# A change to a kernel

A Trainium2 kernel in raw Bass. Each change is traced through the code before it is run; then its result is given, and at the end why.

## The inputs

From the reference program:

~~~python
kernel_name = 'mk_seq_postln_d1_jaxref_r4_21fde0'
_drawn_inputs = setup_inputs
def setup_inputs(seed: int=0):
    np.random.seed(seed)
    _w = jnp.asarray
    def _L0_attn_setup():
        import jax, jax.numpy as jnp
        import numpy as np
        D_MODEL = 512
        NUM_HEADS = 16
        HEAD_DIM = D_MODEL // NUM_HEADS
        def _rotary(x, head_dim):
            T = x.shape[-2]
            pos = jnp.arange(T, dtype=jnp.float32)[:, None]
            dim = jnp.arange(head_dim // 2, dtype=jnp.float32)[None, :]
            angle = pos * (1.0 / jnp.power(10000.0, 2.0 * dim / head_dim))
            cos = jnp.cos(angle)
            sin = jnp.sin(angle)
            x1 = x[..., :head_dim // 2]
            x2 = x[..., head_dim // 2:]
            return jnp.concatenate([x1 * cos - x2 * sin, x2 * cos + x1 * sin], axis=-1)
        key = jax.random.key(seed)
        ks = jax.random.split(key, 9)
        B, T, D, H, HD = (2, 512, D_MODEL, NUM_HEADS, HEAD_DIM)
        s = 1.0 / np.sqrt(D)
        return {'x': jax.random.normal(ks[0], (B, T, D), jnp.float32), 'Wq': jax.random.normal(ks[1], (D, D), jnp.float32) * s, 'bq': jnp.zeros((D,), jnp.float32), 'Wk': jax.random.normal(ks[2], (D, HD), jnp.float32) * s, 'bk': jnp.zeros((HD,), jnp.float32), 'Wv': jax.random.normal(ks[3], (D, HD), jnp.float32) * s, 'bv': jnp.zeros((HD,), jnp.float32), 'Wo': jax.random.normal(ks[4], (D, D), jnp.float32) * s, 'bo': jnp.zeros((D,), jnp.float32)}
    _L0_attn_in = _L0_attn_setup()
    def _L0_ffn_setup():
        import jax, jax.numpy as jnp
        import numpy as np
        EPS = 1e-08
        def _quantize(w):
            gamma = jnp.mean(jnp.abs(w))
            return jnp.clip(jnp.round(w / (gamma + EPS)), -1.0, 1.0)
        def _bitlinear(x, w):
            return jnp.matmul(x, _quantize(w).T)
        key = jax.random.key(seed)
        k1, k2, k3, k4 = jax.random.split(key, 4)
        d, h = (512, 1408)
        x = jax.random.normal(k1, (4, 512, d), dtype=jnp.float32)
        w1 = jax.random.normal(k2, (h, d), dtype=jnp.float32)
        w2 = jax.random.normal(k3, (h, d), dtype=jnp.float32)
        w3 = jax.random.normal(k4, (d, h), dtype=jnp.float32)
        return {'x': x, 'w1': w1, 'w2': w2, 'w3': w3}
    _L0_ffn_in = _L0_ffn_setup()
    _d = {'L0_attn_x': _L0_attn_in['x'], 'L0_attn_Wq': _L0_attn_in['Wq'], 'L0_attn_bq': _L0_attn_in['bq'], 'L0_attn_Wk': _L0_attn_in['Wk'], 'L0_attn_bk': _L0_attn_in['bk'], 'L0_attn_Wv': _L0_attn_in['Wv'], 'L0_attn_bv': _L0_attn_in['bv'], 'L0_attn_Wo': _L0_attn_in['Wo'], 'L0_attn_bo': _L0_attn_in['bo'], 'L0_ffn_w1': _L0_ffn_in['w1'], 'L0_ffn_w2': _L0_ffn_in['w2'], 'L0_ffn_w3': _L0_ffn_in['w3']}
    _x0 = _d['L0_attn_x']
    _d['L0_attn_x'] = jax.random.normal(jax.random.fold_in(jax.random.key(seed), 1), (4, 512, 512), dtype=_x0.dtype)
    del _x0
    return _d
def setup_inputs(seed=0):
    import zlib
    import numpy as np
    out = dict(_drawn_inputs(seed))
    spreads = {'L0_attn_bq': (0.0, 0.553),
     'L0_attn_bk': (0.0, 0.764),
     'L0_attn_bv': (0.0, 0.1),
     'L0_attn_bo': (0.0, 0.1)}
    factors = {}
    for name, (base, spread) in spreads.items():
        noise = np.random.default_rng([zlib.crc32(name.encode()), seed]).standard_normal(out[name].shape)
        drawn = base * np.exp(spread * noise) if base else spread * noise
        out[name] = jnp.asarray(drawn.astype(out[name].dtype))
    for name, factor in factors.items():
        out[name] = (out[name] * factor).astype(out[name].dtype)
    return out
~~~

## The kernel

This version passes the check below. Parts that the changes do not touch are left out, as marked.

~~~python
from contextlib import ExitStack
import numpy as np
import concourse.bass as bass
from concourse import mybir
# ... lines 5 to 10 stand in the diff
P = 128
B, T, D, H, F = 4, 512, 512, 16, 1408
HD = D // H
DT = D // P
TT = T // P
HG = H * HD // P
HPG = H // HG
FT = F // P
SCALE = float(HD) ** -0.5
# ... lines 20 to 24 left out
QR = 2
SUMS = 4
PIECES = 4
SR = 3
UNITS = ["q0", "k", "q1", "q2", "q3"]
BESIDE = (["up0", "up1", "up2", "up3", "q2", "up4", "up5", "up6", "q3"]
          + [f"up{f}" for f in range(7, FT)] + ["dn0", "dn1", "dn2", "dn3"])
FIRST_Q_AT = [3, 7]
DOWN_FIRST = 4
DOWN_CUT = 7
ABS_AT = [0, 0, 1, 1, 2, 3, 4, 5, 9, 9, 10, 10]
# ... lines 36 to 41 stand in the diff
    return isinstance(period, int) and period == B
def is_last(period):
    return isinstance(period, int) and period == B - 1
def norm_count(c, ln, t):
    n = (c * 2 + ln) * TT + t
    if isinstance(c, int) and (c, ln, t) == (B - 2, 1, TT - 1):
        n += TT
    elif isinstance(c, int) and (c, ln) == (B - 1, 0):
        n -= 1
    return n + 1
def late_bank(period, use):
    return "a" if use in ("wo0", "wo2", "wo3") else "b"
def bank_uses(bank, period):
# ... lines 55 to 60 stand in the diff
        uses += [use for use in [f"{stage}{t}" for stage in ("wo", "ht") for t in range(TT)]
                 if late_bank(period, use) == bank]
    if not last and bank == "a":
        uses += ["q1"]
    for h in range(H + 1):
        use = BESIDE[h]
        if use[:1] == "q" and bank == "a" and not last:
            uses.append(use)
        elif use[:2] == "up" and not first:
            uses.append(use)
        elif use[:2] == "dn" and not first and (int(use[2:]) % 2 == 0) == (bank == "a"):
# ... lines 72 to 82 stand in the diff
        def sb(name, shape, dt=F32):
            return ctx.enter_context(nc.sbuf_tensor(name, shape, dt))
        def sem(name):
            return ctx.enter_context(nc.semaphore(name))
        wq_sb = sb("wq_sb", [P, DT, D])
        wo_sb = sb("wo_sb", [P, HG, D])
        small_sb = sb("small_sb", [P, 2 * DT * HD + HG + 1])
        q1 = sb("q1", [P, DT * F], F16)
        q2 = sb("q2", [P, DT * F], F16)
        q3 = sb("q3", [P, FT * D], F16)
        b_sb = sb("b_sb", [P, HD + D])
        table_sb = sb("table_sb", [P, 2 * T + 2 * P])
        xT_sb = sb("xT_sb", [P, DT, T])
        late = sb("late", [P, FT * T + 3 * DT * T])
# ... lines 97 to 106 stand in the diff
        sh_sb = sb("sh_sb", [P, 2 * SR])
        sums = sb("sums", [P, H, TT])
        rc = sb("rc", [P, H, TT])
        rexp = sb("rexp", [P, TT, HPG, HD])
        rT = sb("rT", [P, T])
        cx = sb("cx", [P, HG, T])
        stat = sb("stat", [P, 2, TT, 6])
        mv = sb("mv", [P, 2, TT, 2])
        rstd = sb("rstd", [P, 2, TT])
        nhalf = sb("nhalf", [P, 1])
        asum = sb("asum", [P, 3, SUMS])
        atot = sb("atot", [P, 3])
        ones = sb("ones", [P, P])
# ... lines 120 to 124 left out
        wk_sb = small_sb[:, 0:DT * HD].rearrange("p (k d) -> p k d", k=DT)
        wv_sb = small_sb[:, DT * HD:2 * DT * HD].rearrange("p (k d) -> p k d", k=DT)
        bias = small_sb[:, 2 * DT * HD:]
# ... lines 128 to 136 left out
        def bank(name):
# ... lines 138 to 141 left out
        a_ps = bank("a_ps")
        b_ps = bank("b_ps")
        wq0_in = sem("wq0_in")
        wq_in = sem("wq_in")
        small_in = sem("small_in")
# ... lines 147 to 152 left out
        ones_set = sem("ones_set")
# ... lines 154 to 159 left out
        bias_scaled = sem("bias_scaled")
        xT_in = [sem(f"xT_in{n}") for n in range(2)]
        x_in = sem("x_in")
        bo_added = sem("bo_added")
        a_filled = sem("a_filled")
        a_drained = sem("a_drained")
        b_filled = sem("b_filled")
        b_drained = sem("b_drained")
# ... lines 168 to 173 left out
        hi_done = sem("hi_done")
        lo_done = sem("lo_done")
        k_ready = sem("k_ready")
        q_in = [sem(f"q_in{j}") for j in range(HPG)]
        scored = sem("scored")
        maxed = sem("maxed")
        expd = sem("expd")
# ... lines 181 to 192 left out
        h_hi = sem("h_hi")
        h_lo = sem("h_lo")
        gated = sem("gated")
# ... lines 196 to 201 stand in the diff
        def stand(engine):
            engine.sem_inc(stood, 1)
        def ain(b, use):
            return at_use("a", b, use)
        def bin_(b, use):
            return at_use("b", b, use)
        def wide(n):
            return (a_ps, a_filled, a_drained, ain) if n % 2 == 0 else (b_ps, b_filled, b_drained, bin_)
        def late_tile(b, use):
            if is_tail(b):
                ps = (s_ps + t_ps + [c_ps] + s_ps)[TAIL.index(use)]
                return ps, tail_filled, tail_drained, lambda b, use: TAIL.index(use) + 1
            return wide(0) if late_bank(b, use) == "a" else wide(1)
        def score_ring(b):
            return SR + 1 if isinstance(b, int) and b == 0 else SR
        def score_bank(b, n):
# ... lines 218 to 223 stand in the diff
        @block.sync
        def _(sp):
            def stack(b, g):
                sp.wait_ge(hi_done, b * len(UNITS) + UNITS.index(f"q{g}") + 1)
                for j in range(HPG):
                    for r in (0, 2, 1, 3):
# ... lines 230 to 237 stand in the diff
                    sp.dma_start(xT_sb[:, :, :].rearrange("p k t -> p (k t)")[:, cols],
                                 xT[b, :, cols]).then_inc(xT_in[half], 16)
            def store(c, t):
                sp.wait_ge(normed, norm_count(c, 1, t))
                stand(sp)
                sp.dma_start(out[c, t * P:(t + 1) * P, :], h_sb[:, t, :]).then_inc(h_free, 16)
            def period(b):
                first, last = isinstance(b, int) and b == 0, isinstance(b, int) and b == B - 1
                if first:
                    sp.wait_ge(xT_in[1], 16)
                    sp.dma_start(wq_sb[:, :, P:], wq[:, P:].rearrange("(k p) n -> p k n", p=P)).then_inc(wq_in, 16)
                    sp.dma_start(stage[0][:, 0:DT * F // 2], w1[:, 0:DT * F // 2]).then_inc(w_ffn[0], 16)
                stack(b, 0)
                if first:
                    sp.dma_start(stage[0][:, DT * F // 2:], w1[:, DT * F // 2:]).then_inc(w1_rest, 16)
                    sp.dma_start(stage[1], w2).then_inc(w_ffn[1], 16)
                stack(b, 1)
                if first:
                    sp.dma_start(wo_sb[:, :, :], wo.rearrange("(k p) n -> p k n", p=P)).then_inc(wo_in, 16)
                if not first:
                    sp.wait_ge(normed, (b * 2 - 1) * TT)
                    stand(sp)
                    sp.dma_start(xb, x[b, :, :].rearrange("(t p) d -> p t d", p=P)).then_inc(x_in, 16)
                sp.wait_ge(scored, (b * H + HPG) * TT)
                stand(sp)
                stack(b, 2)
                if first:
                    sp.wait_ge(rounded, PIECES)
                    sp.dma_start(stage[2], w3).then_inc(w_ffn[2], 16)
                sp.wait_ge(scored, (b * H + 2 * HPG) * TT)
                stand(sp)
                stack(b, 3)
                if first:
                    sp.wait_ge(rounded, 2 * PIECES)
# ... lines 272 to 277 stand in the diff
                if not first:
                    for t in range(TT):
                        store(b - 1, t)
            load_xT(0)
            period(0)
            with sp.Fori(1, B - 1) as b:
                period(b)
            period(B - 1)
            for t in range(TT):
                store(B - 1, t)
            sp.wait_ge(h_free, (B + 1) * TT * 16)
        @block.gpsimd
        def _(pool):
            pool.memset(ones[:, :], 1.0).then_inc(ones_set, 1)
            pool.memset(nhalf[:, :], -0.5).then_inc(nhalf_set, 1)
            pool.wait_ge(nhalf_set, 1)
            def cosines(b, name):
                u = UNITS.index(name)
                if name == "k":
                    pool.wait_ge(b_drained, bin_(b, "k"))
                else:
                    pool.wait_ge(a_drained, ain(b, name))
                pool.wait_ge(rotated, b * len(UNITS) + u)
                pool.tensor_tensor(rot[:, 0, :], raw[:, u % 2, :], cos_sb, ALU.mult).then_inc(cos_done, 1)
                if isinstance(b, int) and b == 0 and name in POOL_ROTATES:
                    n = b * len(UNITS) + u
                    pool.wait_ge(swapped, n + 1)
                    pool.tensor_tensor(rot[:, 1, :], rot[:, 1, :], sin_sb, ALU.mult).then_inc(sin_done, 1)
                    pool.wait_ge(sin_done, n + 1)
                    pool.wait_ge(cos_done, n + 1)
                    pool.tensor_tensor(rot[:, 1, :], rot[:, 0, :], rot[:, 1, :], ALU.add).then_inc(rotated, 1)
            def round_weight(n, c):
                w, q = piece(stage[n], c, PIECES), piece((q1, q2, q3)[n], c, PIECES)
                steps = 2 * (n * PIECES + c)
                pool.tensor_scalar(w, w, thr[:, n, 0:1], ROUND, ALU.mult, ALU.add).then_inc(pool_step, 1)
# ... lines 313 to 315 left out
                pool.tensor_scalar(q, w, 1.0, -ROUND, ALU.mult, ALU.add).then_inc(rounded, 1)
            def inverse_std(c, ln, t):
# ... lines 318 to 320 left out
                pool.tensor_scalar(rstd[:, ln, t:t + 1], mv[:, ln, t, 1:2], LN_EPS, None,
                                   ALU.add).then_inc(eps_added, 1)
# ... lines 323 to 325 left out
            def period(b):
                first = isinstance(b, int) and b == 0
                cosines(b, "q0")
                cosines(b, "k")
                if not first:
                    for t in range(TT):
                        inverse_std(b - 1, 0, t)
                cosines(b, "q1")
                cosines(b, "q2")
                if first:
                    pool.wait_ge(thr_step, 2)
                    for c in range(PIECES):
                        round_weight(0, c)
                cosines(b, "q3")
                if first:
                    pool.wait_ge(thr_step, 2 * 2)
                    for c in range(PIECES):
                        round_weight(1, c)
                    pool.wait_ge(thr_step, 2 * 3)
                    for c in range(PIECES):
                        round_weight(2, c)
                pool.wait_ge(x_in, (b + 1) * 16)
                for t in range(TT):
                    pool.tensor_tensor(xb[:, t, :], xb[:, t, :], bo_sb, ALU.add).then_inc(bo_added, 1)
                if not first:
                    for t in range(TT - 1 if is_last(b) else TT):
                        inverse_std(b - 1, 1, t)
# ... lines 353 to 364 left out
        def _(act):
            act.dma_start(wq_sb[:, :, 0:P], wq[:, 0:P].rearrange("(k p) n -> p k n", p=P)).then_inc(wq0_in, 16)
            act.dma_start(small_sb[:, :], small).then_inc(small_in, 16)
            act.dma_start(table_sb[:, :], table).then_inc(table_in, 16)
            act.dma_start(b_sb[:, :], b_rows.partition_broadcast(P)).then_inc(b_in, 16)
            def unit(b, name):
# ... lines 371 to 374 left out
                if name == "k":
                    act.wait_ge(b_filled, bin_(b, name))
                    act.activation(raw[:, u % 2, :], b_ps[:, :], ACT.Identity,
                                   bias=bias[:, HG:HG + 1]).then_inc(b_drained, 1)
                else:
                    g = int(name[1:])
                    act.wait_ge(a_filled, ain(b, name))
                    act.activation(raw[:, u % 2, :], a_ps[:, :], ACT.Identity, bias=bias[:, g:g + 1],
                                   scale=-SCALE).then_inc(a_drained, 1)
            def h_high(b, t):
                ps, filled, drained, at = late_tile(b, f"ht{t}")
                act.wait_ge(filled, at(b, f"ht{t}"))
                act.activation(hT[:, 0, :, t * P:(t + 1) * P], ps[:, :].rearrange("p (k t) -> p k t", k=DT),
                               ACT.Copy, scale=H_SCALE).then_inc(h_hi, 1)
            def tanh(b, f):
                act.wait_ge(a_filled, ain(b, f"up{f}"))
                if f and is_tail(b):
                    act.wait_ge(b_drained, bin_(b, f"up{f - 1}"))
                elif f:
                    act.wait_ge(gated, (b - 1) * FT + f)
                act.activation(th[:, :], a_ps[:, :], ACT.Tanh, scale=0.5 / H_SCALE).then_inc(a_drained, 1)
            def g_high(b, f):
                if is_tail(b):
                    act.wait_ge(b_drained, bin_(b, f"up{f}"))
# ... lines 399 to 402 left out
                act.activation(gT[:, 0, f, :], gated_tile(b, f), ACT.Copy).then_inc(g_hi, 1)
            def exps(b, h, t):
                n = h * TT + t
# ... lines 406 to 413 stand in the diff
                if h >= PTR:
                    act.wait_ge(ctx_filled, b * HG + (h - PTR) // HPG + 1)
                act.activation(pt_sb[:, h % PTR, k, :], t_ps[k % 2][:, :], ACT.Copy).then_inc(pt_act, 1)
# ... lines 417 to 424 left out
            def norm_row(b, g):
                act.wait_ge(a_filled, ain(b, f"r{g}"))
                act.wait_ge(ctx_done, b * HG + g)
                act.activation(rT[:, :], a_ps[:, :], ACT.Copy).then_inc(a_drained, 1)
# ... lines 429 to 449 left out
            def heads(b):
                owed = ""
                for h in range(H + 1):
# ... lines 453 to 467 left out
                        exps(b, h, 3)
                    if h % HPG == 0 and 0 < h < H:
                        norm_row(b, h // HPG - 1)
                    if h >= 1:
                        move(b, h - 1, 2)
            def period(b):
                first = isinstance(b, int)
                unit(b, "q0")
                act.wait_ge(kv_filled, 3 * b + 1)
                act.activation(th[:, :], c_ps[:, :], ACT.Copy).then_inc(kv_drained, 1)
                unit(b, "k")
                act.wait_ge(kv_filled, 3 * b + 2)
                act.activation(vp_sb, c_ps[:, :], ACT.Copy).then_inc(kv_drained, 1)
                if not first:
                    h_high(b, 0)
                    h_high(b, 1)
                    h_high(b, 2)
                    exps(b, 0, 0)
                    exps(b, 0, 1)
                    h_high(b, 3)
                unit(b, "q1")
                if not first:
                    exps(b, 0, 2)
                (first_heads if first else heads)(b)
                norm_row(b, HG - 1)
            act.wait_ge(small_in, 16)
            act.activation(bias[:, 0:HG], bias[:, 0:HG], ACT.Copy, scale=-SCALE).then_inc(bias_scaled, 1)
            act.wait_ge(bias_scaled, 1)
            period(0)
            with act.Fori(1, B) as b:
                period(b)
            for t in range(TT):
                h_high(B, t)
            for f in range(FT):
                tanh(B, f)
                g_high(B, f)
        @block.vector
        def _(dve):
            def thresholds(n):
                dve.wait_ge(abs_total, n + 1)
                dve.tensor_reduce(atot[:, n:n + 1], c_ps[:, 0:SUMS], AX.X, ALU.add).then_inc(total_read, 1)
                dve.wait_ge(total_read, n + 1)
                dve.tensor_scalar(thr[:, n, 1:2], atot[:, n:n + 1], 1.0 / (D * F), Q_EPS, ALU.mult,
# ... lines 511 to 516 stand in the diff
                if name == "k":
                    dve.wait_ge(b_drained, bin_(b, "k"))
                else:
                    dve.wait_ge(a_drained, ain(b, name))
                dve.wait_ge(lo_done, n)
                stand(dve)
                dve.stream_shuffle(rot[:, 1, :], raw[:, u % 2, :],
                                   [(i + HD // 2) % HD for i in range(HD)]).then_inc(swapped, 1)
                if isinstance(b, int) and b == 0 and name in POOL_ROTATES:
                    return
                dve.wait_ge(swapped, n + 1)
                dve.tensor_tensor(rot[:, 1, :], rot[:, 1, :], sin_sb, ALU.mult).then_inc(sin_done, 1)
            def rotate(b, name):
                if isinstance(b, int) and b == 0 and name in POOL_ROTATES:
                    return
                n = b * len(UNITS) + UNITS.index(name)
                dve.wait_ge(sin_done, n + 1)
                dve.wait_ge(cos_done, n + 1)
                dve.tensor_tensor(rot[:, 1, :], rot[:, 0, :], rot[:, 1, :], ALU.add).then_inc(rotated, 1)
# ... lines 536 to 555 stand in the diff
                dve.scalar_tensor_tensor(out=hT[:, 1, :, t * P:(t + 1) * P],
                                         in0=ps[:, :].rearrange("p (k t) -> p k t", k=DT), scalar=H_SCALE,
                                         in1=hT[:, 0, :, t * P:(t + 1) * P], op0=ALU.mult,
                                         op1=ALU.subtract).then_inc(drained, 1)
            def gate(b, f):
                dve.wait_ge(b_filled, bin_(b, f"up{f}"))
                dve.wait_ge(a_drained, ain(b, f"up{f}"))
                if is_tail(b):
                    if f >= 2:
                        dve.wait_ge(g_low_done, f - 1)
                    dve.scalar_tensor_tensor(out=raw[:, f % 2, :], in0=th[:, :], scalar=1.0, in1=b_ps[:, :],
                                             op0=ALU.add, op1=ALU.mult).then_inc(b_drained, 1)
                else:
                    dve.scalar_tensor_tensor(out=b_ps[:, :], in0=th[:, :], scalar=1.0, in1=b_ps[:, :],
                                             op0=ALU.add, op1=ALU.mult).then_inc(gated, 1)
            def g_low(b, f):
                dve.wait_ge(g_hi, (b - 1) * FT + f + 1)
                dve.tensor_tensor(gT[:, 1, f, :], gated_tile(b, f), gT[:, 0, f, :], ALU.subtract
                                  ).then_inc(g_low_done if is_tail(b) else b_drained, 1)
# ... lines 575 to 579 left out
            def norm(c, ln, t, src):
                dve.wait_ge(rstd_done, norm_count(c, ln, t))
                to = xb if ln == 0 and is_last(c) else h_sb
                dve.tensor_scalar(to[:, t, :], src[:, t, :], mv[:, ln, t, 0:1], rstd[:, ln, t:t + 1],
                                  ALU.subtract, ALU.mult).then_inc(normed, 1)
            def ffn_out(b, t):
                ps, filled, drained, at = wide(t)
                dve.wait_ge(filled, at(b, f"dn{t}"))
                if is_tail(b):
                    dve.wait_ge(h_free, B * TT * 16)
                dve.scalar_tensor_tensor(out=h_sb[:, t, :], in0=ps[:, :], scalar=1.0 / G_SCALE,
                                         in1=(xb if is_tail(b) else h_sb)[:, t, :],
                                         op0=ALU.mult, op1=ALU.add).then_inc(drained, 1)
            def ffn_stats(b, t):
                ps, filled, drained, at = wide(t)
                dve.wait_ge(drained, at(b, f"dn{t}"))
                stats(b - 1, 1, t, h_sb)
            def attended(b, t):
                ps, filled, drained, at = late_tile(b, f"wo{t}")
                dve.wait_ge(bo_added, (b - 1) * TT + t + 1)
                dve.wait_ge(filled, at(b, f"wo{t}"))
                dve.tensor_tensor(xb[:, t, :], ps[:, :], xb[:, t, :], ALU.add).then_inc(drained, 1)
            def norm_stats(b, t):
                ps, filled, drained, at = late_tile(b, f"wo{t}")
                dve.wait_ge(drained, at(b, f"wo{t}"))
# ... lines 605 to 613 stand in the diff
                    dve.wait_ge(ctx_filled, b * HG + (h - PTR) // HPG + 1)
                dve.tensor_copy(pt_sb[:, h % PTR, k, :], t_ps[k % 2][:, :]).then_inc(pt_dve, 1)
            def reciprocals(b, g):
                dve.wait_ge(expd, b * H * TT + (g + 1) * HPG * TT)
                hs = slice(g * HPG, (g + 1) * HPG)
                dve.wait_ge(rexp_done, b * HG + g)
                dve.reciprocal(rc[:, hs, :], sums[:, hs, :]).then_inc(recip_done, 1)
                dve.wait_ge(recip_done, b * HG + g + 1)
                dve.tensor_copy(rexp[:, :, :, :], rc[:, hs, :].rearrange("p j t -> p t j").unsqueeze(3)
                                .broadcast_to([P, TT, HPG, HD])).then_inc(rexp_done, 1)
            def normalise(b, g):
# ... lines 625 to 630 stand in the diff
                        row_max(b, h, 0)
                        row_max(b, h, 1)
                    if h >= 1:
                        move(b, h - 1, 1)
                    if h - 1 in FIRST_Q_AT:
                        pairs(b, f"q{QR + FIRST_Q_AT.index(h - 1)}")
# ... lines 637 to 646 left out
                    if h - 1 in FIRST_Q_AT:
                        rotate(b, f"q{QR + FIRST_Q_AT.index(h - 1)}")
                    if h - 2 in FIRST_Q_AT:
                        halves(b, f"q{QR + FIRST_Q_AT.index(h - 2)}")
# ... lines 651 to 658 stand in the diff
                owed = ""
                for h in range(H + 1):
                    use = BESIDE[h]
# ... lines 662 to 685 left out
                    if h == 1:
                        halves(b, "q1")
                    if h and BESIDE[h - 1][:2] == "dn":
                        t = int(BESIDE[h - 1][2:])
                        ffn_out(b, t)
                        ffn_stats(b, t)
                        if t and h < H:
# ... lines 693 to 702 stand in the diff
                if first:
                    dve.wait_ge(b_in, 16)
                else:
# ... lines 706 to 708 left out
                if not first:
# ... lines 710 to 777 left out
        def _(pe):
            pe.wait_ge(wq0_in, 16)
            def project_q(b, g, tiles=range(DT)):
                if tiles[0] == 0:
                    pe.wait_ge(a_drained, ain(b, f"q{g}") - 1)
                for k in tiles:
                    mm = pe.matmul(a_ps[:, :], wq_sb[:, k, g * P:(g + 1) * P], xT_sb[:, k, :],
# ... lines 785 to 790 stand in the diff
                if not is_tail(b):
                    pe.wait_ge(drained, at(b, f"ht{t}") - 1)
                for k in range(DT):
                    mm = pe.transpose(ps[:, k * P:(k + 1) * P],
                                      (xb if is_tail(b) else h_sb)[:, t, k * P:(k + 1) * P], id_sb)
                mm.then_inc(filled, 1)
            def project_out(b, t):
                ps, filled, drained, at = late_tile(b, f"wo{t}")
                if not is_tail(b):
                    pe.wait_ge(drained, at(b, f"wo{t}") - 1)
                for g in range(HG):
                    if t == 0:
                        pe.wait_ge(ctx_done, (b - 1) * HG + g + 1)
                    mm = pe.matmul(ps[:, :], cx[:, g, t * P:(t + 1) * P], wo_sb[:, g, :],
                                   start=(g == 0), stop=(g == HG - 1))
                mm.then_inc(filled, 1)
            def up(b, f, half):
                ps, filled, drained, at = wide(half)
                w = (q1v, q2v)[half]
                if f == 0 and half == 0 and not is_tail(b):
                    pe.wait_ge(b_drained, bin_(b, "ht3"))
                pe.wait_ge(drained, at(b, f"up{f}") - 1)
# ... lines 813 to 825 left out
                mm.then_inc(filled, 1)
            def down(b, t, tiles=range(FT)):
                ps, filled, drained, at = wide(t)
                if tiles[0] == 0:
                    pe.wait_ge(drained, at(b, f"dn{t}") - 1)
                    pe.wait_ge(rounded, 3 * PIECES)
                for f in tiles:
                    if t == 0 and is_tail(b):
                        pe.wait_ge(g_low_done, f + 1)
                    elif t == 0:
                        pe.wait_ge(b_drained, bin_(b, f"up{f}"))
# ... lines 837 to 883 left out
            def turn_sums(b, g):
# ... lines 885 to 889 left out
                mm.then_inc(a_filled, 1)
            def context(b, g):
# ... lines 892 to 895 left out
                pe.wait_ge(ctx_done, b * HG + g)
# ... lines 897 to 903 left out
            def total(n):
                pe.wait_ge(abs_summed, (n + 1) * SUMS)
                pe.wait_ge(ctx_done, n)
                if n == 0:
                    pe.wait_ge(ones_set, 1)
                    pe.wait_ge(kv_drained, 3)
                pe.matmul(c_ps[:, 0:SUMS], ones[:, :], asum[:, n, :], start=True, stop=True).then_inc(abs_total, 1)
# ... lines 911 to 914 left out
            def first_heads(b):
                for h in range(H + 1):
# ... lines 917 to 931 left out
                    if h < H:
                        part_of_q(b, h, 1)
                    if h % HPG == 0 and h:
# ... lines 935 to 940 stand in the diff
                    if 0 < h < H:
                        score(b, h, 0)
                        score(b, h, 1)
# ... lines 944 to 959 left out
                    if use[:2] == "dn":
                        down(b, int(use[2:]), range(DOWN_FIRST, FT if h < H else LAST_CUT if is_last(b) else DOWN_CUT))
                    if h >= 1:
                        turn(b, h - 1, 2)
# ... lines 964 to 976 stand in the diff
                    project_q(b, 1, [0, 1])
                    pe.wait_ge(table_in, 16)
                    keys(b)
                    value_parts(b)
                    project_q(b, 1, [2, 3])
                else:
                    pe.wait_ge(xT_in[0], (b + 1) * 16)
                    pe.wait_ge(xT_in[1], (b + 1) * 16)
                    project_q(b, 0)
                    key_parts(b)
                    project_out(b, 0)
                    keys(b)
                    value_parts(b)
                    project_out(b, 1)
                    project_out(b, 2)
                    turn_h(b, 0)
                    score(b, 0, 0)
                    project_out(b, 3)
                    turn_h(b, 1)
                    score(b, 0, 1)
                    score(b, 0, 2)
                    project_q(b, 1, [0, 1])
                    turn_h(b, 2)
                    project_q(b, 1, [2, 3])
                    turn_h(b, 3)
                values(b)
                (first_heads if first else heads)(b)
                if not first and not is_last(b):
                    down(b, TT - 1, range(DOWN_CUT, DOWN_CUT + 2))
                context(b, HG - 1)
                if not first and not is_last(b):
                    down(b, TT - 1, range(DOWN_CUT + 2, FT))
# ... lines 1009 to 1064 left out
~~~

## The check

Each version is built for the chip and then run in the instruction-level simulator with its race detector on. The run must end, and the outputs must be finite and agree with the reference within bounds. A version can fail by a data race, a semaphore race, a deadlock, NaN or inf, wrong values, a read of memory that it has not written, or a refusal by the build. The simulator fills memory that was never written with NaN and refuses most reads of bytes that still belong to an earlier tile.

## Change 1, to the kernel above

~~~diff
--- before.py
+++ after.py
@@ -5,6 +5,7 @@
 F32 = mybir.dt.float32
 F32R = mybir.dt.float32r
 F16 = mybir.dt.float16
+I32 = mybir.dt.int32
 ALU = mybir.AluOpType
 ACT = mybir.ActivationFunctionType
 AX = mybir.AxisListType
@@ -36,6 +37,15 @@
 TOTAL_AT = [3, 7, 11]
 POOL_ROTATES = ("q1", "q2", "q3")
 ROUND = 1.5 * 2.0 ** 23
+TOP = 11
+EXPONENT = 0x7F800000
+SIZE_AT = [11, 12]
+BOUND_AT = 13
+SCALE_AT = 14
+FIRST = slice(0, 2)
+REST = slice(2, 3)
+EVERY = slice(0, 3)
+SCALE_OF = {"q0": 0, "k": 1, "q1": 2, "q2": 2, "q3": 2}
 TAIL = [f"{stage}{t}" for stage in ("wo", "ht") for t in range(TT)]
 LAST_CUT = 6
 def is_tail(period):
@@ -55,6 +65,8 @@
     first = isinstance(period, int) and period == 0
     last = is_tail(period)
     uses = []
+    if first and bank == "b":
+        uses += ["scale"]
     if not last:
         uses += ["q0"] if bank == "a" else ["k"]
     if not first and not last:
@@ -72,11 +84,15 @@
             uses.append(use)
         if h % HPG == 0 and h and bank == "a" and not last:
             uses.append(f"r{h // HPG - 1}")
+        if first and bank == "a" and h == 0:
+            uses.append("scale_rest")
+        if h == SCALE_AT and bank == "a" and not last and not is_last(period):
+            uses.append("next_scale")
     return uses
 def at_use(bank, period, use):
     count = bank_uses(bank, period).index(use) + 1
-    if isinstance(period, int) and period == 0:
-        return count
+    if isinstance(period, int):
+        return count + sum(len(bank_uses(bank, p)) for p in range(period))
     return len(bank_uses(bank, 0)) + (period - 1) * len(bank_uses(bank, None)) + count
 def layer(nc, xT, x, wq, small, wo, b_rows, w1, w2, w3, table, out):
     with ExitStack() as ctx:
@@ -97,10 +113,18 @@
         raw = sb("raw", [P, 2, T])
         rot = sb("rot", [P, 2, T])
         th = sb("th", [P, T])
-        hi = sb("hi", [P, T], F32R)
-        lo = sb("lo", [P, T], F32R)
-        q_st = sb("q_st", [P, QR * HPG, T], F32R)
-        k_st = sb("k_st", [P, T], F32R)
+        hi = sb("hi", [P, T], F16)
+        lo = sb("lo", [P, T], F16)
+        q_st = sb("q_st", [P, QR * HPG, T], F16)
+        k_st = sb("k_st", [P, T], F16)
+        wmax = sb("wmax", [P, 3])
+        bmax = sb("bmax", [P, 3])
+        xmax = sb("xmax", [P, 2])
+        part = sb("part", [P, 3])
+        power = sb("power", [P, 3])
+        grow = sb("grow", [P, 3])
+        shrink = sb("shrink", [P, 2, 2])
+        top = sb("top", [P, 2 * SR])
         v_sb = sb("v_sb", [P, TT, HD])
         p_sb = sb("p_sb", [P, 2, TT, T])
         pt_sb = sb("pt_sb", [P, PTR, TT, T])
@@ -196,6 +220,15 @@
         g_hi = sem("g_hi")
         g_low_done = sem("g_low_done")
         h_free = sem("h_free")
+        w_sized = sem("w_sized")
+        x_sized = sem("x_sized")
+        bounded = sem("bounded")
+        power_step = sem("power_step")
+        x_merged = sem("x_merged")
+        shrink_step = sem("shrink_step")
+        grow_set = sem("grow_set")
+        shrink_set = sem("shrink_set")
+        top_found = sem("top_found")
         tail_filled = sem("tail_filled")
         tail_drained = sem("tail_drained")
         stood = sem("stood")
@@ -218,6 +251,8 @@
             return (s_ps + [b_ps])[n % score_ring(b)][:, :]
         def gated_tile(b, f):
             return raw[:, f % 2, :] if is_tail(b) else b_ps[:, :]
+        def sets(b, rest):
+            return 1 + rest if isinstance(b, int) and b == 0 else b + 2
         def piece(ap, c, pieces=PIECES):
             return ap[:, c * DT * F // pieces:(c + 1) * DT * F // pieces]
         block = ctx.enter_context(nc.Block())
@@ -230,8 +265,8 @@
                         half = (hi, lo)[r % 2]
                         if j == 0 and r == 1:
                             sp.wait_ge(lo_done, b * len(UNITS) + UNITS.index(f"q{g}") + 1)
-                        sp.dma_start(q_st[HD * r:HD * (r + 1), g % QR * HPG + j, :].bitcast(F32),
-                                     half[HD * j:HD * (j + 1), :].bitcast(F32)).then_inc(q_in[j], 16)
+                        sp.dma_start(q_st[HD * r:HD * (r + 1), g % QR * HPG + j, :],
+                                     half[HD * j:HD * (j + 1), :]).then_inc(q_in[j], 16)
             def load_xT(b):
                 for half in range(2):
                     cols = slice(half * DT * T // 2, (half + 1) * DT * T // 2)
@@ -272,6 +307,7 @@
                     sp.sem_inc(h_free, 16 * TT)
                     sp.dma_start(xb, x[b, :, :].rearrange("(t p) d -> p t d", p=P)).then_inc(x_in, 16)
                 if not last:
+                    sp.wait_ge(x_sized, (b + 1) * 2)
                     sp.wait_ge(a_filled, ain(b, "q3"))
                     stand(sp)
                     load_xT(b + 1)
@@ -406,8 +442,11 @@
                 act.wait_ge(maxed, b * H * TT + n + 1)
                 if t == 0:
                     act.wait_ge(transposed, b * H * TT + max(h - 1, 0) * TT)
+                if n == 0 or n == HPG * TT:
+                    act.wait_ge(shrink_set, sets(b, int(n > 0)))
                 act.activation(p_sb[:, h % 2, t, :], score_bank(b, n), ACT.Exp,
-                               bias=sh_sb[:, n % (2 * SR):n % (2 * SR) + 1], scale=-1.0,
+                               bias=sh_sb[:, n % (2 * SR):n % (2 * SR) + 1],
+                               scale=shrink[:, 1, min(h // HPG, 1):min(h // HPG, 1) + 1],
                                accum_out=sums[:, h, t:t + 1]).then_inc(expd, 1)
             def move(b, h, k):
                 act.wait_ge(transposed, b * H * TT + h * TT + k + 1)
@@ -511,6 +550,57 @@
                                   ALU.add).then_inc(thr_step, 1)
                 dve.wait_ge(thr_step, 2 * n + 1)
                 dve.reciprocal(thr[:, n, 0:1], thr[:, n, 1:2]).then_inc(thr_step, 1)
+            def x_size(b, half):
+                dve.wait_ge(xT_in[half], (b + 1) * 16)
+                if half == 0:
+                    dve.wait_ge(bounded, 0 if isinstance(b, int) and b == 0 else b + 1)
+                stand(dve)
+                dve.tensor_reduce(xmax[:, half:half + 1],
+                                  xT_sb[:, half * DT // 2:(half + 1) * DT // 2, :].rearrange("p k t -> p (k t)"),
+                                  AX.X, ALU.max, apply_absolute_value=True).then_inc(x_sized, 1)
+            def w_size(col):
+                cols = {0: wq_sb[:, :, 0:P], 1: wk_sb[:, :, :], 2: wq_sb[:, :, P:]}[col]
+                added = {0: bias[:, 0:1], 1: bias[:, HG:HG + 1], 2: bias[:, 1:HG]}[col]
+                dve.tensor_reduce(wmax[:, col:col + 1], cols, AX.XY, ALU.max,
+                                  apply_absolute_value=True).then_inc(w_sized, 1)
+                dve.tensor_reduce(bmax[:, col:col + 1], added, AX.X, ALU.max,
+                                  apply_absolute_value=True).then_inc(w_sized, 1)
+            def bound(b, cols):
+                if cols != REST:
+                    dve.wait_ge(x_sized, 2 * (b + 1))
+                    stand(dve)
+                    dve.tensor_tensor(xmax[:, 0:1], xmax[:, 0:1], xmax[:, 1:2], ALU.max).then_inc(x_merged, 1)
+                    dve.wait_ge(x_merged, b + 1)
+                dve.wait_ge(w_sized, 2 * cols.stop)
+                stand(dve)
+                dve.scalar_tensor_tensor(out=part[:, cols], in0=wmax[:, cols], scalar=xmax[:, 0:1],
+                                         in1=bmax[:, cols], op0=ALU.mult, op1=ALU.add).then_inc(bounded, 1)
+            def scales(b, cols, rest, ps, filled, drained, count):
+                n = sets(b, rest) - 1
+                dve.wait_ge(filled, count)
+                stand(dve)
+                dve.tensor_scalar(power[:, cols], ps[:, cols], 2.0 ** -50, 2.0 ** 60, ALU.max,
+                                  ALU.min).then_inc(drained, 1)
+                dve.wait_ge(drained, count)
+                stand(dve)
+                dve.tensor_scalar(power[:, cols].bitcast(I32), power[:, cols].bitcast(I32), EXPONENT, None,
+                                  ALU.bitwise_and).then_inc(power_step, 1)
+                dve.wait_ge(power_step, n + 1)
+                stand(dve)
+                dve.tensor_scalar(grow[:, cols].bitcast(I32), power[:, cols].bitcast(I32), -1.0,
+                                  float((254 + TOP) << 23), ALU.mult, ALU.add).then_inc(grow_set, 1)
+            def shrinks(b, cols, rest):
+                n = sets(b, rest)
+                part_of = slice(0, 1) if cols == FIRST else slice(1, 2) if cols == REST else slice(0, 2)
+                qs = power[:, 0:1] if cols == FIRST else power[:, 2:3] if cols == REST else power[:, 0:3:2]
+                if not (isinstance(b, int) and b == 0):
+                    dve.wait_ge(expd, b * H * TT)
+                dve.wait_ge(power_step, n)
+                stand(dve)
+                dve.tensor_scalar(shrink[:, 0, part_of], qs, power[:, 1:2], 2.0 ** (-2 * TOP), ALU.mult,
+                                  ALU.mult).then_inc(shrink_step, 1)
+                dve.tensor_scalar(shrink[:, 1, part_of], qs, power[:, 1:2], -2.0 ** (-2 * TOP), ALU.mult,
+                                  ALU.mult).then_inc(shrink_set, 1)
             def pairs(b, name):
                 u = UNITS.index(name)
                 n = b * len(UNITS) + u
@@ -536,20 +626,26 @@
             def halves(b, name):
                 n = b * len(UNITS) + UNITS.index(name)
                 dve.wait_ge(rotated, n + 1)
+                col = SCALE_OF[name]
+                dve.wait_ge(grow_set, sets(b, int(col == 2)))
                 if name == "k":
-                    dve.tensor_copy(k_st[0:64, :], rot[0:64, 1, :]).then_inc(k_ready, 1)
-                    dve.tensor_copy(k_st[64:128, :], rot[64:128, 1, :]).then_inc(hi_done, 1)
+                    dve.tensor_scalar(k_st[0:64, :], rot[0:64, 1, :], grow[0:64, col:col + 1], None,
+                                      ALU.mult).then_inc(k_ready, 1)
+                    dve.tensor_scalar(k_st[64:128, :], rot[64:128, 1, :], grow[64:128, col:col + 1], None,
+                                      ALU.mult).then_inc(hi_done, 1)
                     dve.wait_ge(hi_done, n + 1)
-                    dve.tensor_tensor(k_st[64:128, :], rot[64:128, 1, :], k_st[64:128, :].bitcast(F32),
-                                      ALU.subtract).then_inc(lo_done, 1)
+                    dve.scalar_tensor_tensor(out=k_st[64:128, :], in0=rot[64:128, 1, :],
+                                             scalar=grow[64:128, col:col + 1], in1=k_st[64:128, :],
+                                             op0=ALU.mult, op1=ALU.subtract).then_inc(lo_done, 1)
                 else:
                     g = int(name[1:])
                     for j in range(HPG):
                         dve.wait_ge(q_in[j], (b * HG + g) * 16 * 4)
-                    dve.tensor_copy(hi[:, :], rot[:, 1, :]).then_inc(hi_done, 1)
+                    dve.tensor_scalar(hi[:, :], rot[:, 1, :], grow[:, col:col + 1], None,
+                                      ALU.mult).then_inc(hi_done, 1)
                     dve.wait_ge(hi_done, n + 1)
-                    dve.tensor_tensor(lo[:, :], rot[:, 1, :], hi[:, :].bitcast(F32),
-                                      ALU.subtract).then_inc(lo_done, 1)
+                    dve.scalar_tensor_tensor(out=lo[:, :], in0=rot[:, 1, :], scalar=grow[:, col:col + 1],
+                                             in1=hi[:, :], op0=ALU.mult, op1=ALU.subtract).then_inc(lo_done, 1)
             def h_low(b, t):
                 ps, filled, drained, at = late_tile(b, f"ht{t}")
                 dve.wait_ge(h_hi, (b - 1) * TT + t + 1)
@@ -605,9 +701,14 @@
                 stats(b - 1, 0, t, xb)
             def row_max(b, h, t):
                 n = h * TT + t
+                j, slot = min(h // HPG, 1), slice(n % (2 * SR), n % (2 * SR) + 1)
+                if n == 0 or n == HPG * TT:
+                    dve.wait_ge(shrink_set, sets(b, int(n > 0)))
                 dve.wait_ge(scored, b * H * TT + n + 1)
-                dve.tensor_reduce(sh_sb[:, n % (2 * SR):n % (2 * SR) + 1], score_bank(b, n), AX.X,
-                                  ALU.min).then_inc(maxed, 1)
+                dve.tensor_reduce(top[:, slot], score_bank(b, n), AX.X, ALU.min).then_inc(top_found, 1)
+                dve.wait_ge(top_found, b * H * TT + n + 1)
+                dve.tensor_scalar(sh_sb[:, slot], top[:, slot], shrink[:, 0, j:j + 1], None,
+                                  ALU.mult).then_inc(maxed, 1)
             def move(b, h, k):
                 dve.wait_ge(transposed, b * H * TT + h * TT + k + 1)
                 if h >= PTR:
@@ -625,6 +726,13 @@
                 dve.wait_ge(ctx_filled, b * HG + g + 1)
                 dve.wait_ge(a_drained, ain(b, f"r{g}"))
                 dve.tensor_tensor(cx[:, g, :], c_ps[:, :], rT[:, :], ALU.mult).then_inc(ctx_done, 1)
+            def next_scales(b, h):
+                if h in SIZE_AT:
+                    x_size(b + 1, SIZE_AT.index(h))
+                if h == BOUND_AT:
+                    bound(b + 1, EVERY)
+                if h == SCALE_AT:
+                    scales(b + 1, EVERY, 1, a_ps, a_filled, a_drained, ain(b, "next_scale"))
             def first_heads(b):
                 for h in range(H + 1):
                     if h < H:
@@ -651,8 +759,14 @@
                     if h == 0:
                         pairs(b, "q1")
                         rotate(b, "q1")
+                        dve.wait_ge(wq_in, 16)
+                        w_size(2)
+                        bound(b, REST)
                     if h == 1:
+                        scales(b, REST, 1, a_ps, a_filled, a_drained, ain(b, "scale_rest"))
+                        shrinks(b, REST, 1)
                         halves(b, "q1")
+                    next_scales(b, h)
                     if h in TOTAL_AT:
                         thresholds(TOTAL_AT.index(h))
             def heads(b):
@@ -693,10 +807,24 @@
                             norm(b - 1, 1, t - 1, h_sb)
                     if h >= 1:
                         move(b, h - 1, 3)
+                    if not is_last(b):
+                        next_scales(b, h)
             def period(b):
                 first = isinstance(b, int) and b == 0
                 if first:
+                    dve.wait_ge(wq0_in, 16)
+                    dve.wait_ge(small_in, 16)
+                    dve.wait_ge(bias_scaled, 1)
+                    x_size(b, 0)
+                    w_size(0)
+                    w_size(1)
+                    x_size(b, 1)
+                    bound(b, FIRST)
+                    scales(b, FIRST, 0, b_ps, b_filled, b_drained, bin_(b, "scale"))
+                    shrinks(b, FIRST, 0)
                     dve.wait_ge(table_in, 16)
+                else:
+                    shrinks(b, EVERY, 1)
                 pairs(b, "q0")
                 rotate(b, "q0")
                 halves(b, "q0")
@@ -785,6 +913,10 @@
                                    start=(k == 0), stop=(k == DT - 1))
                 if tiles[-1] == DT - 1:
                     mm.then_inc(a_filled, 1)
+            def add_parts(cols, n, ps, filled, drained, count):
+                pe.wait_ge(bounded, n)
+                pe.wait_ge(drained, count - 1)
+                pe.matmul(ps[:, cols], ones[:, :], part[:, cols], start=True, stop=True).then_inc(filled, 1)
             def turn_h(b, t):
                 ps, filled, drained, at = late_tile(b, f"ht{t}")
                 pe.wait_ge(normed, norm_count(b - 1, 0, t))
@@ -935,6 +1067,10 @@
                         turn_sums(b, h // HPG - 1)
                     if h in TOTAL_AT:
                         total(TOTAL_AT.index(h))
+                    if h == 0:
+                        add_parts(REST, 2, a_ps, a_filled, a_drained, ain(b, "scale_rest"))
+                    if h == SCALE_AT:
+                        add_parts(EVERY, b + 3, a_ps, a_filled, a_drained, ain(b, "next_scale"))
             def heads(b):
                 for h in range(H + 1):
                     use = BESIDE[h]
@@ -964,13 +1100,18 @@
                         turn(b, h - 1, 3)
                     if h % HPG == 0 and h:
                         turn_sums(b, h // HPG - 1)
+                    if h == SCALE_AT and not is_last(b):
+                        add_parts(EVERY, b + 3, a_ps, a_filled, a_drained, ain(b, "next_scale"))
             def period(b):
                 first = isinstance(b, int) and b == 0
                 if first:
                     pe.wait_ge(xT_in[0], 16)
                     project_q(b, 0, [0, 1])
                     pe.wait_ge(xT_in[1], 16)
-                    project_q(b, 0, [2, 3])
+                    project_q(b, 0, [2])
+                    pe.wait_ge(ones_set, 1)
+                    add_parts(FIRST, 1, b_ps, b_filled, b_drained, bin_(b, "scale"))
+                    project_q(b, 0, [3])
                     pe.wait_ge(small_in, 16)
                     key_parts(b)
                     pe.wait_ge(wq_in, 16)
~~~

### Trace

1. The hunks, in the diff's order.
   - `I32` is added, along with the constants `TOP`, `SIZE_AT`, `BOUND_AT`, `SCALE_AT`, the slices and `SCALE_OF`.
   - `bank_uses` gains "scale" (bank b, period 0), "scale_rest" (bank a, period 0, h 0) and "next_scale" (bank a, h 14, absent for the tail and for `is_last`).
   - `at_use` sums real list lengths for int periods.
   - `hi`, `lo`, `q_st` and `k_st` become F16. Small buffers `wmax` to `top` and nine semaphores are added. `sets` is added.
   - SP: the stack DMAs lose their bitcasts, and `load_xT` waits on `x_sized`.
   - ACT `exps`: a wait on `shrink_set`, and a pointer scale.
   - DVE: `x_size`, `w_size`, `bound`, `scales`, `shrinks`, scaled `halves`, a two-step `row_max`, `next_scales`, and calls in `first_heads`, `heads` and `period`.
   - PE: `add_parts`, called in period 0, at h 0 and at h 14.

2. Arithmetic. `grow` has bits (265 - e) << 23, so it is 2^(11-k) for `power` = 2^k. All these integers are multiples of 2^23 below 2^32, hence exact in fp32. `shrink` = pq·pk·2^-22 = 1/(grow_q·grow_k), and `exps` uses its negative as scale with bias `shrink`·min, which matches the old exp(min - score). The bound omits a factor of 4 for the four contraction tiles. A scaled value is therefore below about 2^12·4·√2 = 2^14.5, and fp16 holds 65504. The values hold.

3. Operands. `add_parts` is an fp32 matmul of 2, 1 or 3 columns, shaped like `total`. The `scalar_tensor_tensor` in `halves` mixes fp32 and F16 as `h_low` does, with all operands on partitions 64 to 127 for `k`. The four F16 buffers shrink, so space is not a concern.

4. First-period counts. `w_size(0)` and `w_size(1)` give `w_sized` 4, and `bound(FIRST)` waits 2·2 = 4. REST waits 6 after `w_size(2)`. `bounded` becomes 1, then 2, then 3 for period 1; `add_parts(EVERY, b + 3, ...)` at b = 0 waits 3. `power_step` is 1, 2, 3, and `sets` gives 1, 2, b+2 = 3. These agree. `w_size` reads biases after `bias_scaled` and `wq_sb[:, :, P:]` after `wq_in`.

5. Can DVE's start in period 0 lock with PE? DVE needs `b_filled` 1. PE issues `add_parts(FIRST, ...)` after `xT_in[1]` and `ones_set`, needing only `bounded` 1 and `b_drained` 0. No cycle. How `keys` and `first_heads` guard their own banks is in omitted lines.

6. Can DVE's wait for `xT_in` 32 at h 11 of period 0 lock? `load_xT(1)` needs `x_sized` 2, `a_filled` for q3 and `rounded` 8. The last comes from Pool after `thr_step` 4, which DVE reaches at h 7. SP's `stack(b, 3)` needs `halves` of q3 at h 9. All precede h 11.

7. Buffer reuse. `x_size(b)` overwrites `xmax` after `bounded` b+1, which counts the previous `bound`. `part` is rewritten only after DVE has waited for the matmul's fill. `shrinks` waits `expd` for b·64 before overwriting what ACT reads. `row_max` reads `shrink[:, 0]`, whose own `shrink_step` nothing waits on; the wait on `shrink_set` is for the next instruction of the same DVE queue, which the Trainium skill's PSUM page calls strict FIFO.

8. "next_scale" in a middle period, bank a. The end of the list is dn0 (h 13), next_scale (h 14), dn2 (h 15), r3 (h 16). PE waits for dn0's drain, which `ffn_out` does at DVE's h 14 before `next_scales`. DVE then waits for PE's fill, issued after `turn(b, h - 1, 3)`, whose `transposed` DVE already needs. No cycle here.

9. The last period is number 3. With int 3, `not is_last(period)` drops next_scale, so bank a ends dn0, dn2, r3. PE skips it by `if h == SCALE_AT and not is_last(b):`, and DVE by `if not is_last(b): next_scales(b, h)`. Do all engines see int 3? SP calls `period(B - 1)`. PE's and DVE's drivers are left out, but their bodies test `is_last(b)`, which only an int can satisfy. ACT differs: `with act.Fori(1, B) as b: period(b)` runs periods 1, 2 and 3 with one symbolic b, and `first = isinstance(b, int)` relies on that.

10. ACT's count in period 3. `norm_row(b, HG - 1)` does `act.wait_ge(a_filled, ain(b, f"r{g}"))`. For symbolic b, `at_use` takes the index in `bank_uses("a", None)`, where `is_last(None)` is false, so next_scale stands before r3. The base is len(period 0) + 2·len(None). PE's base for int 3 is the sum over periods 0, 1 and 2, the same number, as periods 1 and 2 both have next_scale. PE's r3 thus has number c, and ACT waits for c+1. r0, r1 and r2 come before h 14 and still match.

11. Can some later fill reach c+1? r3 is bank a's last use of period 3. The tail's list for bank a begins with up0, as late uses are excluded there and run on `tail_filled`. PE's `up` first waits `pe.wait_ge(drained, at(b, f"up{f}") - 1)`, that is `a_drained` c, which includes ACT's drain of r3. That drain is the activation held behind c+1.

12. A second tie closes earlier. DVE's `normalise` for g = 3 waits `a_drained` of r3 before `ctx_done`, and the tail's `project_out(B, 0)` waits `ctx_done` (B-1)·HG + 4. PE, DVE and ACT all stop. The old lists had no `is_last` term, so the symbolic and int counts coincided; the new condition in `bank_uses` broke that for ACT alone.

13. Weighing. The earlier places close on the printed lines, or rest on omitted guards that give no positive fault. The r3 wait at the end of period 3 asks for one fill more than exists before its own drain, on every schedule. The forecast is a deadlock, with ACT at `a_filled` in `norm_row(3, 3)`.

Verdict before the run: it deadlocks (chance of passing: 4 in 100).

### Result

The version deadlocked.

~~~text
DeadlockException: Deadlock detected!
simulate(): machine quiescent with 42 timeline(s) still parked — deadlock:
  core 0 I-1622: parked on SemWait { wait: SyncWait { sync_type: semaphore, id: 123, ant_name: Some("a_filled"), wait_mode: sem_ge_reg, wait_value: None, wait_reg: Some("Activation_tmp_1619") }, receive_overhead_ns: 4 }
  core 0 I-3812: parked on SemWait { wait: SyncWait { sync_type: semaphore, id: 124, ant_name: Some("a_drained"), wait_mode: sem_ge_imm, wait_value: Some(84), wait_reg: None }, receive_overhead_ns: 7 }
  core 0 I-413: parked on SemWait { wait: SyncWait { sync_type: semaphore, id: 154, ant_name: Some("normed"), wait_mode: sem_ge_imm, wait_value: Some(23), wait_reg: None }, receive_overhead_ns: 0 }
  core 0 I-7088: parked on SemWait { wait: SyncWait { sync_type: semaphore, id: 149, ant_name: Some("ctx_done"), wait_mode: sem_ge_imm, wait_value: Some(16), wait_reg: None }, receive_overhead_ns: 29 }
[cut]
~~~

## Trying a fix

Steps 9 to 12 found it: I-1622 is ACT's r3 wait, resolving to `a_filled` 85 where only 84 fills exist (10 + 25 + 25 + 24). I-3812 awaits `a_drained` 84, I-7088 `ctx_done` 16. ACT needs an integer last period. The message is cut.

~~~diff
--- before.py
+++ after.py
@@ -511,5 +511,5 @@
                         move(b, h - 1, 2)
             def period(b):
-                first = isinstance(b, int)
+                first = isinstance(b, int) and b == 0
                 unit(b, "q0")
                 act.wait_ge(kv_filled, 3 * b + 1)
@@ -534,6 +534,7 @@
             act.wait_ge(bias_scaled, 1)
             period(0)
-            with act.Fori(1, B) as b:
+            with act.Fori(1, B - 1) as b:
                 period(b)
+            period(B - 1)
             for t in range(TT):
                 h_high(B, t)
~~~

With integer 3, `ain` omits `next_scale`, so ACT's last r3 wait asks for 84, the fill that PE supplies. Earlier indices and all base counts stay equal. The tightened `first` keeps period 3 on `heads`. The risk is a left-out ACT line that takes any integer for period 0, or a fault in the tail, which has not yet run. Both look unlikely, so a pass is expected. Chance of passing: 87 in 100.

The patched version passed the check.

The run confirms the patch: it ends, and outputs pass. The 84 fills named in the try are those through period 3, not all that exist: the tail's `up0` would be the 85th, but PE's `up` first waits for `a_drained` 84. The fault is cured, because ACT now counts period 3 with the same list as PE and DVE. No added wait or lost part of the change shows in the printed lines. The two hunks were run only together, and the patched version was not run on a chip. No other printed loop shows the slip; the drivers of Pool, DVE and PE are left out.

## Why change 1 failed

The rule comes from the code: the count that a semaphore wait asks for has to be one that its producer reaches while the wait still holds. A different list does no harm where the counts agree, as for r0 to r2. A wait for a value that its semaphore cannot reach stops any chip too, as the Trainium skill's page on hangs describes unsatisfiable waits. Before the change no term of the lists depended on `is_last`, which kept ACT's symbolic loop over the last period harmless.

The trace in hindsight. The forecast of a deadlock was right, and steps 9 to 12 decided it. Step 5 left the bank guards of `keys` and `first_heads` to unprinted lines, and step 3's comparison with `h_low` rests on a dtype of `hT` that is not printed. The failing run reached period 3, so no lock arose in the first period, which settles the questions about locks in steps 5 and 6. The patched version passed, so its values, its bank guards and its tail hold under the check as well.

To carry over. When a use is added to a counted semaphore list under a condition such as `is_last`, check for every engine whether it reaches that period with an integer or with a symbolic loop variable, and compare the two counts for each use after the new one.
